# A change to a kernel

A Trainium2 kernel in raw Bass. Each change is traced through the code before it is run; then its result is given, and at the end why.

## The inputs

From the reference program:

~~~python
kernel_name = 'mk_decoder_postln_d2_seqx_r8_df1e29'
~~~

The reference program's inputs, by name, type and shape:

~~~text
x: float32 [1, 1024, 128]
ctx_1024: float32 [1, 6404, 128]
mask_BxS2_ik0: int32 [1, 6404]
L0_attn_W_qkv: float32 [384, 128]
L0_attn_W_out: float32 [128, 128]
L0_xattn_Wq: float32 [128, 128]
L0_xattn_bq: float32 [128]
L0_xattn_Wk: float32 [128, 128]
L0_xattn_bk: float32 [128]
L0_xattn_Wv: float32 [128, 128]
L0_xattn_bv: float32 [128]
L0_xattn_Wo: float32 [128, 128]
L0_xattn_bo: float32 [128]
L0_ffn_Wqkv: float32 [6, 128, 3072]
L0_ffn_q_scale: float32 [6, 64]
L0_ffn_k_scale: float32 [6, 64]
L0_ffn_Wo: float32 [6, 1024, 128]
L0_ffn_ln_g: float32 [6, 128]
L0_ffn_ln_b: float32 [6, 128]
L0_ffn_W1: float32 [6, 128, 682]
L0_ffn_b1: float32 [6, 682]
L0_ffn_W2: float32 [6, 341, 128]
L0_ffn_b2: float32 [6, 128]
L1_attn_qkv_w: float32 [384, 128]
L1_attn_q_norm_w: float32 [8]
L1_attn_q_norm_b: float32 [8]
L1_attn_k_norm_w: float32 [8]
L1_attn_k_norm_b: float32 [8]
L1_attn_proj_w: float32 [128, 128]
L1_attn_proj_b: float32 [128]
L1_xattn_Wq: float32 [128, 1024]
L1_xattn_Wk: float32 [128, 1024]
L1_xattn_Wv: float32 [128, 1024]
L1_xattn_Wo: float32 [1024, 128]
L1_xattn_bo: float32 [128]
L1_ffn_w_gate: float32 [384, 128]
L1_ffn_w_up: float32 [384, 128]
L1_ffn_w_down: float32 [128, 384]
~~~

## The kernel

This version passes the check below. Parts that the changes do not touch are left out, as marked.

~~~python
from contextlib import ExitStack
import numpy as np
import concourse.bass as bass
from concourse import mybir
F32 = mybir.dt.float32
F32R = mybir.dt.float32r
BF16 = mybir.dt.bfloat16
ALU = mybir.AluOpType
ACT = mybir.ActivationFunctionType
AX = mybir.AxisListType
P = 128
T = 1024
D = 128
NTOK = T // P
BANK = 512
EPS = 1e-5
MASKED = -1e30
KEYS = 6404
SMALL_HEADS = 16
SMALL_DIM = D // SMALL_HEADS
GROUP = 64
WIN = 32
LDIM = 64
LHEADS = 16
LINNER = LHEADS * LDIM
LPAIRS = LHEADS // 2
SPAN = P + WIN
HID = int(D * 4 * 2 / 3)
HCH = [(0, 128), (128, 128), (256, HID - 256)]
QDIM = 384
QBLOCK = 32
ROUND = 1.5 * 2.0 ** 23
def at(i, per, c):
    return c if i is None else i * per + c
def runs(tiles):
    out = []
    for n, (_, size) in enumerate(tiles):
        if out and out[-1][0] == size:
            out[-1] = (size, out[-1][1], n + 1)
        else:
            out.append((size, n, n + 1))
    return out
class Scope:
    def __init__(self, nc, ctx, tag):
        self.nc, self.ctx, self.tag = nc, ctx, tag
        self.sems = []
        ctx.callback(self.clear_semaphores)
    def clear_semaphores(self):
        if self.sems:
            self.nc.clear_and_free_semaphores(self.sems)
            self.nc.all_engine_barrier()
    def sb(self, name, shape, dt=F32):
        return self.ctx.enter_context(self.nc.sbuf_tensor(f"{self.tag}_{name}", shape, dt))
    def ps(self, name, shape, dt=F32):
        return self.ctx.enter_context(self.nc.psum_tensor(f"{self.tag}_{name}", shape, dt))
    def sem(self, name):
        self.sems.append(self.nc.alloc_semaphore(f"{self.tag}_{name}"))
        return self.sems[-1]
class Norm:
# ... lines 60 to 89 left out
    def vector(self, dve, i=None, gain=None, shift=None):
        dve.wait_ge(self.mean_done, at(i, 1, 1))
        dve.tensor_tensor(self.dev[:], self.z[:], self.psum[:], ALU.subtract).then_inc(self.dev_done, 1)
        dve.wait_ge(self.std_done, at(i, 1, 1))
        dve.reciprocal(self.inv[:], self.inv[:]).then_inc(self.inv_done, 1)
        dve.wait_ge(self.spread_done, at(i, 1, 1))
        if gain is None:
            dve.tensor_tensor(self.out[:], self.dev[:], self.psum[:], ALU.mult).then_inc(self.done, 1)
        else:
            dve.scalar_tensor_tensor(out=self.dev[:], in0=self.dev[:], scalar=gain, in1=self.psum[:],
                                     op0=ALU.mult, op1=ALU.mult).then_inc(self.gain_done, 1)
            dve.wait_ge(self.gain_done, at(i, 1, 1))
            dve.tensor_scalar(self.out[:], self.dev[:], shift, None, ALU.add).then_inc(self.done, 1)
    def scalar(self, act, i=None):
        act.wait_ge(self.dev_done, at(i, 1, 1))
        act.activation(self.sq[:], self.dev[:], ACT.Square).then_inc(self.sq_done, 1)
        act.wait_ge(self.var_done, at(i, 1, 1))
        act.activation(self.inv[:], self.psum[:, 0:NTOK], ACT.Sqrt, bias=self.eps[:, 0:1]).then_inc(self.std_done, 1)
# ... lines 108 to 113 left out
        def _(sp):
            sp.dma_start(g.xT[:], A["xT"]).then_inc(loaded, 16)
            sp.dma_start(g.ident[:], A["ident"]).then_inc(loaded, 16)
            sp.wait_ge(loaded, 32)
        @block.vector
        def _(dve):
            dve.memset(g.mean_mat[:], 1.0 / D)
            dve.memset(g.eps[:], EPS)
def linear_attention_stage(nc, A, g):
    BUCKET = 64
    NB = T // BUCKET
    with ExitStack() as ctx:
# ... lines 126 to 135 left out
        sums = s.sb("sums", [P, NB, D + 1])
# ... lines 137 to 168 left out
        def _(sp):
            sp.dma_start(w_qkv[:], A["W_qkvT"]).then_inc(loaded, 16)
            sp.dma_start(w_out[:], A["W_outT"]).then_inc(loaded, 16)
            sp.dma_start(same_head[:], A["same_head"]).then_inc(loaded, 16)
# ... lines 173 to 229 left out
        def _(dve):
            n_link = [0]
            def linked(ins):
                n_link[0] += 1
                ins.then_inc(link, 1)
                dve.wait_ge(link, n_link[0])
            dve.memset(v[:, :, D:D + 1], 1.0).then_inc(ones_set, 1)
            linked(dve.memset(sums[:, 0, :], 0.0))
            for t in range(NTOK):
                dve.wait_ge(kv_done, 2 * (t + 1))
                linked(dve.tensor_reduce(peak[:], heads(qkv_ps[:, t % 2, 0:D]), AX.X, ALU.max))
                dve.tensor_tensor(heads(q[:, t, :]), heads(qkv_ps[:, t % 2, 0:D]),
                                  peak[:].unsqueeze(2).to_broadcast([P, SMALL_HEADS, SMALL_DIM]),
                                  ALU.subtract).then_inc(q_shifted, 1)
                dve.wait_ge(q_exp, t + 1)
                linked(dve.tensor_reduce(total[:], heads(q[:, t, :]), AX.X, ALU.add))
# ... lines 246 to 258 left out
            mask = same_head[:].unsqueeze(1).to_broadcast([P, NB, D])
            dve.tensor_tensor(mats[:, :, 0, :], sums[:, :, 0:D], mask, ALU.mult).then_inc(mats_done, 1)
            dve.tensor_tensor(mats[:, :, 1, :], sums[:, :, D:D + 1].to_broadcast([P, NB, D]), mask,
                              ALU.mult).then_inc(mats_done, 1)
# ... lines 263 to 272 left out
def masked_attention_stage(nc, A, g):
    NCH = A["mask_rows"].shape[0]
    G, H = D // GROUP, GROUP // SMALL_DIM
    HEADS = G * H
    NT = BANK // P
    TILES = HEADS * NT
    SCALE = SMALL_DIM ** -0.5
    with ExitStack() as outer:
# ... lines 281 to 292 left out
        BK, BV = 2 * P + GROUP + 1, 2 * P + GROUP + 2
# ... lines 294 to 310 left out
            def _(sp):
                for to, src in ((mask[:], A["mask_rows"]), (consts[:], A["chunk_consts"]),
                                (w[:], A["L0_xattn_w"].rearrange("o p n -> p o n")),
                                (w_o[0:GROUP], A["L0_xattn_wo"].rearrange("o p n -> p o n")),
                                (bias_o[:], A["L0_xattn_bo"]), (head_rows[:], A["head_rows"]),
                                (peak_rows[:], A["peak_rows"])):
                    sp.dma_start(to, src).then_inc(loaded, 16)
            @block.tensor
            def _(pe):
                pe.wait_ge(loaded, 16 * 7)
                for n in range(G):
                    for h in range(2):
                        last = pe.matmul(q_ps[:, n, cols(h)], w[:, n, 0:P], g.xT[:, cols(h)], start=True, stop=True)
                    last.then_inc(q_done, 1)
                pe.wait_ge(flag_done, 1)
                pe.matmul(small[0:NCH, 0:1], consts[:, 0:NCH], flag[:], start=True, stop=True).then_inc(place_ps, 1)
                pe.wait_ge(pick_done, 1)
                pe.matmul(small2[0:1, 0:NCH], consts[:, 2 * NCH:2 * NCH + 1], pick[:], start=True, stop=True)
                pe.matmul(small2[0:1, NCH:NCH + 1], consts[:, 2 * NCH + 1:2 * NCH + 2], flag[:],
                          start=True, stop=True, skip_group_check=True).then_inc(list_ps, 1)
            @block.scalar
            def _(act):
                for n in range(G):
                    act.wait_ge(q_done, n + 1)
                    act.activation(q_hi[:, n, :], q_ps[:, n, :], ACT.Identity, bias=w[:, n, BK - 1:BK])\
                       .then_inc(hi_done, 1)
            @block.gpsimd
            def _(pool):
                pool.memset(q_lm[GROUP:P, :, :].bitcast(F32), 0.0)
                pool.memset(w_o[GROUP:P, :, :], 0.0)
# ... lines 341 to 343 left out
                def linked(ins):
                    n_link[0] += 1
                    ins.then_inc(link, 1)
                    dve.wait_ge(link, n_link[0])
# ... lines 348 to 364 left out
        def chunk(eng, a):
            c = eng.value_load(chunk_list[0:1, bass.ds(a, 1)], min_val=0, max_val=NCH - 1)
            return c, eng.snap(c * BANK)
        with ExitStack() as ctx:
# ... lines 369 to 378 left out
            S = {n: s.sem(n) for n in names}
            NS = HEADS * NTOK // 2
            block = ctx.enter_context(nc.Block())
            @block.sync
            def _(sp):
                with sp.Fori(0, count(sp)) as a:
                    c, start = chunk(sp, a)
                    sp.wait_ge(S["lo_done"], a * (G + 1) + 1)
                    sp.dma_start(keys[:], A["ctxT"][:, bass.ds(start, BANK)]).then_inc(S["loaded"], 16)
                    sp.dma_start(m_int[:], A["mask_rows"][bass.ds(c, 1), :]).then_inc(S["loaded"], 16)
            @block.tensor
            def _(pe):
                pe.wait_ge(S["set_up"], 1)
                with pe.Fori(0, count(pe)) as a:
                    pe.wait_ge(S["loaded"], a * 32 + 32)
                    for n in range(G):
                        pe.matmul(k_ps[:, n, :], w[:, n, P:2 * P], keys[:], start=True, stop=True)\
                          .then_inc(S["k_done"], 1)
                    pe.wait_ge(S["lo_done"], a * (G + 1) + (G + 2))
                    for hd in range(HEADS):
                        pe.wait_ge(S["q_done"], a * HEADS + (hd + 1))
# ... lines 400 to 410 left out
            def _(act):
                with act.Fori(0, count(act)) as a:
                    for n in range(G):
                        act.wait_ge(S["k_done"], a * G + (n + 1))
                        act.activation(k_hl[:, n, :], k_ps[:, n, :], ACT.Identity, bias=w[:, n, BK:BK + 1])\
                           .then_inc(S["hi_done"], 1)
            @block.vector
            def _(dve):
                dve.memset(m_one[:], 1.0)
                dve.memset(m_row[:], 0.0).then_inc(S["set_up"], 1)
                dve.sem_inc(S["lo_done"], 1)
                with dve.Fori(0, count(dve)) as a:
                    for n in range(G):
                        dve.wait_ge(S["hi_done"], a * G + (n + 1))
                        dve.scalar_tensor_tensor(out=k_hl[GROUP:P, n, :], in0=k_ps[GROUP:P, n, :],
                                                 scalar=w[GROUP:P, n, BK:BK + 1], in1=k_hl[GROUP:P, n, :],
                                                 op0=ALU.add, op1=ALU.subtract).then_inc(S["lo_done"], 1)
                    dve.wait_ge(S["loaded"], a * 32 + 32)
                    dve.tensor_scalar(m_row[0:1, :], m_int[:], 0.0, MASKED, ALU.is_equal, ALU.mult)\
                       .then_inc(S["lo_done"], 1)
                    for hd in range(HEADS + 1):
                        if hd < HEADS:
# ... lines 433 to 450 left out
        with ExitStack() as ctx:
# ... lines 452 to 461 left out
            p_full = s.sb("p_full", [P, 2, T])
            p_hi = s.sb("p_hi", [P, 2, T], F32R)
            p_lo = s.sb("p_lo", [P, 2, T], F32R)
            sums = s.sb("sums", [P, G, T])
# ... lines 466 to 472 left out
            S = {n: s.sem(n) for n in names}
# ... lines 474 to 477 left out
            def _(sp):
                with sp.Fori(0, count(sp)) as a:
                    c, start = chunk(sp, a)
                    sp.wait_ge(S["proj_done"], a * (2 * G) + 1)
                    sp.dma_start(keys[:], A["ctxT"][:, bass.ds(start, BANK)]).then_inc(S["loaded"], 16)
                    sp.dma_start(m_int[:], A["mask_cols"][:, bass.ds(c * NT, NT)]).then_inc(S["loaded"], 16)
            @block.tensor
            def _(pe):
# ... lines 486 to 492 left out
                with pe.Fori(0, count(pe)) as a:
                    pe.wait_ge(S["loaded"], a * 32 + 32)
                    pe.wait_ge(S["exp_done"], a * TILES + 1)
                    pe.wait_ge(S["acc_free"], a * HEADS + 1)
                    for n in range(G):
# ... lines 498 to 506 left out
                    for x in range(TILES + 2):
                        hd, j = x // NT, x % NT
                        if x < TILES:
                            if j == 0:
                                pe.wait_ge(S["q_done"], a * HEADS + (hd + 1))
                            if x >= 2:
                                pe.wait_ge(S["exp_done"], a * TILES + x)
                            key = slice(j * P, (j + 1) * P)
                            for h in range(2):
# ... lines 516 to 520 left out
                        if x >= 2:
                            hd, j = (x - 2) // NT, (x - 2) % NT
                            pe.wait_ge(S["lo_done"], a * TILES + (x - 1))
                            for h in range(2):
                                last = pe.matmul(acc[:, hd % 2, cols(h)], v_h1[:, hd // H, j, :],
                                                 p_lo[:, x % 2, cols(h)], start=False, stop=(j == NT - 1),
                                                 skip_group_check=True)
                            last.then_inc(S["pv_lo_done"], 1)
                        if 1 <= x < TILES + 1:
                            hd, j = (x - 1) // NT, (x - 1) % NT
# ... lines 531 to 549 left out
            def _(act):
# ... lines 551 to 554 left out
                act.sem_inc(S["exp_done"], 1)
                with act.Fori(0, count(act)) as a:
# ... lines 557 to 564 left out
                    for x in range(TILES):
                        act.wait_ge(S["s_ps"], a * TILES + (x + 1))
                        if x >= 2:
                            act.wait_ge(S["pv_hi_done"], a * TILES + (x - 1))
                            act.wait_ge(S["lo_done"], a * TILES + (x - 1))
                        src = sc[:, 2 * (x % 2):2 * (x % 2) + 2, :]
                        for to, sem in ((p_hi, "exp_hi_done"), (p_full, "exp_done")):
# ... lines 572 to 575 left out
            def _(pool):
                cells = ((k_h1[GROUP:P], 0.0), (v_l0[:, :, :, GROUP:P], 0.0), (v_h1[:, :, :, GROUP:P], 1.0),
                         (k_h1[GROUP:GROUP + H], 1.0))
                for n, (ap, value) in enumerate(cells):
                    if n:
                        pool.wait_ge(S["pool_set"], n)
                    pool.memset(ap.bitcast(F32), value).then_inc(S["pool_set"], 1)
                pool.wait_ge(S["pool_set"], len(cells))
                pool.sem_inc(S["set_up"], 1)
            @block.vector
            def _(dve):
# ... lines 587 to 592 left out
                with dve.Fori(0, count(dve)) as a:
                    dve.wait_ge(S["loaded"], a * 32 + 32)
                    dve.tensor_scalar(m_key[:], m_int[:], 0.0, -3e38, ALU.is_equal, ALU.mult)
                    def head_queries(hd):
                        if hd >= 2:
                            dve.wait_ge(S["s_ps"], a * TILES + NT * (hd - 1))
                        dve.tensor_scalar(q_head[:, hd % 2, :], q_hi[:, hd // H, :],
                                          head_rows[:, hd % H:hd % H + 1], None, ALU.mult)
                        dve.tensor_scalar(q_low[:, hd % 2, :], q_lm[:, hd // H, :],
                                          peak_rows[:, hd % H:hd % H + 1], None, ALU.mult).then_inc(S["q_done"], 1)
                    for n in range(G):
                        dve.wait_ge(S["hi_done"], a * (2 * G) + (n + 1))
                        dve.tensor_copy(k_h1[0:GROUP, n, :], k_hl[0:GROUP, n, :])
                        dve.scalar_tensor_tensor(out=k_hl[GROUP:P, n, :], in0=sc[GROUP:P, n, :],
                                                 scalar=w[GROUP:P, n, BK:BK + 1], in1=k_hl[GROUP:P, n, :],
                                                 op0=ALU.add, op1=ALU.subtract).then_inc(S["proj_done"], 1)
                    for n in range(G):
                        dve.wait_ge(S["proj_ps"], a * (2 * G) + (G + n + 1))
# ... lines 611 to 615 left out
                    for n in range(G):
                        dve.wait_ge(S["hi_done"], a * (2 * G) + (G + n + 1))
                        dve.tensor_tensor(v_l0[:, n, :, 0:GROUP], v_full[:, n, :, :], v_h1[:, n, :, 0:GROUP],
                                          ALU.subtract).then_inc(S["proj_done"], 1)
                    def evacuate(hd):
                        dve.wait_ge(S["pv_lo_done"], a * TILES + NT * (hd + 1))
                        dve.wait_ge(S["acc_free"], a * HEADS + (hd + 1))
                        dve.scalar_tensor_tensor(out=sums[:, hd // H, :], in0=acc[:, hd % 2, :],
                                                 scalar=head_rows[:, hd % H:hd % H + 1], in1=sums[:, hd // H, :],
                                                 op0=ALU.mult, op1=ALU.add).then_inc(S["acc_free"], 1)
                    for hd in range(HEADS):
                        if hd + 1 < HEADS:
                            head_queries(hd + 1)
                        for j in range(NT):
                            x = hd * NT + j
                            dve.wait_ge(S["exp_done"], a * TILES + (x + 2))
                            if x >= 2:
                                dve.wait_ge(S["pv_lo_done"], a * TILES + (x - 1))
                            dve.tensor_tensor(p_lo[:, x % 2, :], p_full[:, x % 2, :], p_hi[:, x % 2, :],
                                              ALU.subtract).then_inc(S["lo_done"], 1)
                            if j == 2 and hd:
                                evacuate(hd - 1)
                    evacuate(HEADS - 1)
                    dve.wait_ge(S["acc_free"], a * HEADS + (HEADS + 1))
                inv = (y[0:GROUP, :], p_full[0:GROUP, 0, :])
                for n in range(G):
                    last = dve.reciprocal(inv[n], sums[GROUP:P, n, :])
                last.then_inc(S["inv_done"], 1)
                dve.wait_ge(S["inv_done"], 1)
                for n in range(G):
                    last = dve.tensor_tensor(o[0:GROUP, n, :], sums[0:GROUP, n, :],
                                             inv[n], ALU.mult)
                last.then_inc(S["o_done"], 1)
                dve.wait_ge(S["o_done"], 1)
                dve.wait_ge(S["y_ps"], 1)
                dve.scalar_tensor_tensor(out=y[:], in0=acc[:, 0, :], scalar=bias_o[:, 0:1], in1=g.xT[:],
                                         op0=ALU.add, op1=ALU.add).then_inc(S["z_done"], 1)
                norm.vector(dve)
def full_attention_stage(nc, A, g, name, N, scale, q_src, k_src=None, v_src=None, first=0, G=16, shared=False):
    last_head = first + G == A[name + "_w"].shape[0]
    from_context = k_src is None
    chunks = [(c, min(BANK, N - c)) for c in range(0, N, BANK)]
    tiles = [(c, min(P, N - c)) for c in range(0, N, P)]
    NT, NCH, PER = len(tiles), len(chunks), BANK // P
    chunk_tiles = [tiles[PER * c:PER * c + PER] for c in range(NCH)]
    def schedule(sums, fills, ends):
        steps = [[] for _ in range(NT + 4)]
        if ends:
            steps[0] += [("U", 0, 0)]
            steps[2] += [("I", 0, 0), ("I", 1, 0)]
            steps[3] += [("Y", 0, 0)]
            steps[4] += [("Y", 1, 0)]
        if fills:
            steps[1] += [("Q", 0, 0)]
            steps[3] += [("Q", 1, 0)]
            if shared and sums:
                for n in range(NCH * NTOK):
                    steps[4 + n // 4] += [("M", n // NTOK, n % NTOK)]
            for c in [] if shared and sums else range(NCH):
                start = min(PER * c + PER, NT)
                steps[start].insert(0, ("K", c, 0))
                steps[start + 1] += [("M", c, 0), ("M", c, 1)]
                steps[start + 2] += [("V", c, 0), ("M", c, 2), ("M", c, 3)]
                steps[start + 3] += [("M", c, 4), ("M", c, 5)]
                steps[min(start + 4, NT + 3)] += [("M", c, 6), ("M", c, 7)]
            steps[NT if shared and sums else NT + 3] += [("T", 0, 0), ("T", 1, 0)]
        x, out = 0, []
        for step in steps:
            out.append([(x + n, *item) for n, item in enumerate(step)])
            x += len(step)
        return out, x
    parts = [(False, True, False), (True, True, True), (True, False, True), (False, False, True)]
    tables = [schedule(*p) for p in parts]
    X0, X1, X2 = (t[1] for t in tables[:3])
    projected = [max([x + 1 for step in t[0] for x, kind, _, _ in step if kind == "Y"], default=0) for t in tables]
    HI = 2 + 2 * NCH
    HI1 = 2 if shared else HI
    LOOPS = G - 1
    with ExitStack() as ctx:
        s = Scope(nc, ctx, f"{name}{first}")
        if from_context:
            k_src = v_src = s.sb("ctxT", [P, N])
        w = s.sb("w", [P, 3 * P])
        w_o = s.sb("w_o", [P, P])
        bias_o = s.sb("bias_o", [P, 1])
        k_hl = s.sb("k_hl", [P, N], F32R)
        k_h1 = s.sb("k_h1", [P, N], F32R)
        v_hl = s.sb("v_hl", [P, NT, P], F32R)
        next_hh = s.sb("next_hh", [P, T], F32R)
        next_lo = s.sb("next_lo", [GROUP, T], F32R)
        q_hh = s.sb("q_hh", [P, T], F32R)
        q_lm = s.sb("q_lm", [P, T], F32R)
        p_full = s.sb("p_full", [P, 3, T])
        p_hi = s.sb("p_hi", [P, 2, T], F32R)
        p_lo = s.sb("p_lo", [P, 2, T], F32R)
        part = s.sb("part", [P, 2, NTOK])
        top = s.sb("top", [P, NTOK])
        one = s.sb("one", [P, 1])
        p_sum = s.sb("p_sum", [P, T])
        whole = s.sb("whole", [P, T])
        inv = s.sb("inv", [P, NTOK])
        o = s.sb("o", [P, T])
        y = g.y
        sc = s.ps("sc", [P, 4, BANK])
        acc = s.ps("acc", [P, T])
        ring = s.ps("ring", [P, 2, BANK])
        names = ("consts", "set_up", "pool_set", "w_loaded", "wo_loaded", "ctx_loaded", "ring_ps", "ring_free",
                 "hi_done", "copy_done", "top_done", "inv_done", "q_copied", "s_ps", "exp_hi_done", "exp_done",
                 "lo_done", "sum_done", "pv_hi_done", "pv_lo_done", "acc_copied", "y_sum")
        S = {n: s.sem(n) for n in names}
        norm = Norm(s, "ln", y, g.xT, g, acc, S["y_sum"], 0,
                    work=(p_full[:, 0, :], p_full[:, 1, :]))
        block = ctx.enter_context(nc.Block())
        cols = lambda h: slice(h * BANK, (h + 1) * BANK)
        def run(eng, body):
            body(None, *parts[0], tables[0][0], 0, 0)
            with eng.Fori(0, LOOPS) as i:
                body(i, *parts[1], tables[1][0], X0, 0)
            body(None, *parts[2], tables[2][0], X0 + LOOPS * X1, LOOPS)
            body(None, *parts[3], tables[3][0], X0 + LOOPS * X1 + X2, G)
        def turn(i, per, before, c):
            return before + c if i is None else i * per + (before + c)
        @block.sync
        def _(sp):
            sp.dma_start(w[:], A[name + "_w"][first]).then_inc(S["w_loaded"], 16)
            sp.dma_start(bias_o[:], A[name + "_bo"]).then_inc(S["consts"], 16)
            for half in range(2):
                sp.dma_start(w_o[half * GROUP:(half + 1) * GROUP, :], A[name + "_wo"][first])\
                  .then_inc(S["wo_loaded"], 16)
            for c, width in chunks if from_context else []:
                sp.dma_start(k_src[:, c:c + width], A["ctxT"][:, c:c + width]).then_inc(S["ctx_loaded"], 16)
                sp.wait_ge(S["ctx_loaded"], 16 * (c // BANK + 1))
# ... lines 748 to 761 left out
        def _(pe):
            pe.wait_ge(S["set_up"], 2)
            def body(i, sums, fills, ends, steps, x0, h0):
                n = lambda per, c: turn(i, per, h0 * per, c)
                r = lambda x: turn(i, X1, x0, x)
                if sums:
                    pe.wait_ge(S["q_copied"], n(1, 1))
                    pe.wait_ge(S["ring_free"], r(0))
                    pe.wait_ge(S["copy_done"], NCH if shared else n(NCH, NCH))
                def item(x, kind, c, t):
                    b = (x0 + x) % 2
                    if x0 + x >= 2:
                        pe.wait_ge(S["ring_free"], r(x - 1))
                    if kind == "Q":
                        if c == 0:
                            pe.wait_ge(S["w_loaded"], turn(i, 16, 0 if i is None else 16, 16))
                        last = pe.matmul(ring[:, b, :], w[:, 0:P], q_src[:, cols(c)], start=True, stop=True)
                    elif kind == "K":
# ... lines 780 to 794 left out
                    elif kind == "T":
                        if c == 0:
                            pe.wait_ge(S["top_done"], turn(i, NCH, 0 if i is None else NCH, NCH))
                        for m in range(4):
                            last = pe.matmul(ring[:, b, m * P:(m + 1) * P],
# ... lines 800 to 819 left out
                for j, items in enumerate(steps):
# ... lines 821 to 823 left out
                    if sums and j < NT:
                        c, size = tiles[j]
                        if j >= 2:
                            pe.wait_ge(S["exp_done"], n(NT, j - 1))
                        for h in range(2):
                            to = sc[0:size, 2 * (j % 2) + h, :]
# ... lines 830 to 832 left out
                    if sums and 2 <= j < NT + 2:
                        t = j - 2
                        c, size = tiles[t]
                        pe.wait_ge(S["lo_done"], n(NT, t + 1))
                        for h in range(2):
                            last = pe.matmul(acc[:, cols(h)], v_hl[0:size, t, :], p_lo[0:size, t % 2, cols(h)],
                                             start=False, stop=(t == NT - 1), skip_group_check=True)
                        last.then_inc(S["pv_lo_done"], 1)
                    for it in items[split:split + 1]:
                        item(*it)
# ... lines 843 to 858 left out
        def _(act):
            act.wait_ge(S["set_up"], 2)
            def body(i, sums, fills, ends, steps, x0, h0):
                n = lambda per, c: turn(i, per, h0 * per, c)
                r = lambda x: turn(i, X1, x0, x)
                hi = [0]
                def item(x, kind, c, t):
# ... lines 866 to 871 left out
                    elif kind == "K":
                        lo, width = chunks[c]
                        act.activation(k_hl[:, lo:lo + width], ring[:, b, 0:width], ACT.Copy)\
                           .then_inc(S["hi_done"], 1)
                        act.wait_ge(S["hi_done"], turn(i, HI1, 0 if i is None else HI, hi[0]))
                        act.activation(k_h1[0:GROUP, lo:lo + width], k_hl[0:GROUP, lo:lo + width], ACT.Copy)\
                           .then_inc(S["copy_done"], 1)
# ... lines 879 to 884 left out
                for j, items in enumerate(steps):
# ... lines 886 to 888 left out
                    if sums and j < NT:
# ... lines 890 to 892 left out
                        if j >= 2:
                            act.wait_ge(S["pv_hi_done"], n(NT, j - 1))
                            act.wait_ge(S["lo_done"], n(NT, j - 1))
                        if j == 0 or j >= 3:
                            act.wait_ge(S["sum_done"], n(NT, max(j - 1, 1)))
# ... lines 898 to 900 left out
                    if sums and j == NT + 1:
                        act.wait_ge(S["pv_lo_done"], n(NT, NT))
                        act.activation(whole[:], acc[:], ACT.Copy).then_inc(S["acc_copied"], 1)
                    if fills and j == NT:
                        act.wait_ge(S["ring_ps"], r(items[0][0] + 1))
                        act.activation(q_hh[:], next_hh[:], ACT.Copy)
                        act.activation(q_lm[0:GROUP, :], next_lo[:], ACT.Copy).then_inc(S["q_copied"], 1)
# ... lines 908 to 913 left out
        def _(pool):
# ... lines 915 to 922 left out
            pool.sem_inc(S["sum_done"], 1)
            def body(i, sums, fills, ends, steps, x0, h0):
                if not sums:
                    return
                n = lambda per, c: turn(i, per, h0 * per, c)
                for j, (c, size) in enumerate(tiles):
                    p = p_full[0:size, j % 3, :]
                    pool.wait_ge(S["exp_done"], n(NT, j + 1))
                    if j == 0:
                        pool.wait_ge(S["ring_ps"], turn(i, X1, x0, 1))
                        ins = pool.tensor_tensor(p_sum[:], p, one[:].to_broadcast([P, T]), ALU.mult)
                    else:
                        pool.wait_ge(S["sum_done"], n(NT, j + 1))
                        ins = pool.tensor_tensor(p_sum[0:size, :], p_sum[0:size, :], p, ALU.add)
                    ins.then_inc(S["sum_done"], 1)
            run(pool, body)
        @block.vector
        def _(dve):
# ... lines 941 to 945 left out
            if first == 0:
                dve.tensor_scalar(y[:], g.xT[:], bias_o[:, 0:1], None, ALU.add).then_inc(S["y_sum"], 1)
            else:
                dve.sem_inc(S["y_sum"], 1)
            def body(i, sums, fills, ends, steps, x0, h0):
                n = lambda per, c: turn(i, per, h0 * per, c)
                r = lambda x: turn(i, X1, x0, x)
                fill = lambda per, c: turn(i, per, 0 if i is None else per, c)
                hi = 0
                for j, items in enumerate(steps):
                    for x, kind, c, t in items:
                        b = (x0 + x) % 2
                        if kind in "QKV":
                            hi += 1
                            dve.wait_ge(S["hi_done"], turn(i, HI1, 0 if i is None else HI, hi))
                        else:
                            dve.wait_ge(S["ring_ps"], r(x + 1))
                        if kind == "Q":
                            last = dve.tensor_tensor(next_lo[:, cols(c)], ring[0:GROUP, b, :],
                                                     next_hh[0:GROUP, cols(c)], ALU.subtract)
                        elif kind == "K":
                            lo, width = chunks[c]
                            key = slice(lo, lo + width)
                            last = dve.tensor_tensor(k_hl[GROUP:P, key], ring[GROUP:P, b, 0:width],
                                                     k_hl[GROUP:P, key], ALU.subtract)
                        elif kind == "V":
                            for size, lo, up in runs(chunk_tiles[c]):
                                src = ring[0:size, b, lo * P:up * P].rearrange("p (t e) -> p t e", e=P)
                                at_tile = slice(PER * c + lo, PER * c + up)
                                last = dve.tensor_tensor(v_hl[0:size, at_tile, GROUP:P], src[:, :, 0:GROUP],
                                                         v_hl[0:size, at_tile, 0:GROUP], ALU.subtract)
                        elif kind == "M":
                            width = chunks[c][1]
                            if t == 0 and c >= 2:
                                dve.wait_ge(S["top_done"], fill(NCH, c - 1))
                            last = dve.tensor_reduce(part[:, c % 2, t:t + 1], ring[:, b, 0:width], AX.X, ALU.max)
                        elif kind == "T":
                            last = dve.tensor_scalar(q_lm[GROUP:GROUP + 1, cols(c)], ring[GROUP:GROUP + 1, b, :],
                                                     -1.0, None, ALU.mult)
                        elif kind == "U":
                            dve.reciprocal(inv[:], ring[:, b, 0:NTOK]).then_inc(S["inv_done"], 1)
                            dve.wait_ge(S["inv_done"], n(1, 1))
                            dve.sem_inc(S["ring_free"], 1)
                            last = None
                        elif kind == "I":
                            if c == 0:
                                dve.wait_ge(S["acc_copied"], n(1, 1))
                            last = dve.tensor_tensor(o[:, cols(c)], whole[:, cols(c)], ring[:, b, :], ALU.mult)
                        elif kind == "Y":
                            dve.wait_ge(S["y_sum"], n(2, 1 + c))
                            dve.tensor_tensor(y[:, cols(c)], y[:, cols(c)], ring[:, b, :], ALU.add)\
                               .then_inc(S["y_sum"], 1)
                            dve.wait_ge(S["y_sum"], n(2, 2 + c))
                            dve.sem_inc(S["ring_free"], 1)
                            last = None
                        if last is not None:
                            last.then_inc(S["ring_free"], 1)
                        if kind == "M" and t == NTOK - 1:
                            dve.wait_ge(S["ring_free"], r(x + 1))
                            if c == 0:
                                last = dve.tensor_copy(top[:], part[:, 0, :])
                            else:
                                dve.wait_ge(S["top_done"], fill(NCH, c))
                                last = dve.tensor_tensor(top[:], top[:], part[:, c % 2, :], ALU.max)
                            last.then_inc(S["top_done"], 1)
                    if sums and j < NT:
                        c, size = tiles[j]
                        dve.wait_ge(S["exp_done"], n(NT, j + 1))
                        if j >= 2:
                            dve.wait_ge(S["pv_lo_done"], n(NT, j - 1))
                        dve.tensor_tensor(p_lo[0:size, j % 2, :], p_full[0:size, j % 3, :], p_hi[0:size, j % 2, :],
                                          ALU.subtract).then_inc(S["lo_done"], 1)
            run(dve, body)
            if last_head:
                norm.vector(dve)
def small_heads_prologue(nc, A, g):
    HD = SMALL_HEADS * 2
    with ExitStack() as ctx:
        s = Scope(nc, ctx, "pre")
        w_qk = s.sb("w_qk", [P, 2 * D])
        gain = s.sb("gain", [P, 2 * D])
        shift = s.sb("shift", [P, 2 * D])
        qk = s.sb("qk", [P, NTOK, 2 * D])
        sq = s.sb("sq", [P, NTOK, 2 * D])
        mean = s.sb("mean", [P, NTOK * HD])
        std = s.sb("std", [P, NTOK * HD])
        kmean = s.sb("kmean", [P, 1])
        qk_ps = s.ps("qk_ps", [P, 4, BANK])
        tr_ps = s.ps("tr_ps", [P, 2 * T])
        loaded = s.sem("loaded")
        qk_done = s.sem("qk_done")
        link = s.sem("link")
        dev_done = s.sem("dev_done")
        sq_done = s.sem("sq_done")
        var_done = s.sem("var_done")
        std_done = s.sem("std_done")
        normed = s.sem("normed")
        tr_done = s.sem("tr_done")
        block = ctx.enter_context(nc.Block())
        heads = lambda ap: ap.rearrange("p t (h e) -> p (t h) e", e=SMALL_DIM)
        spread = lambda ap: ap.unsqueeze(2).to_broadcast([P, NTOK * HD, SMALL_DIM])
        @block.sync
        def _(sp):
            sp.dma_start(w_qk[:], A["L1_w_qkT"]).then_inc(loaded, 16)
            sp.dma_start(gain[:], A["L1_gain"]).then_inc(loaded, 16)
            sp.dma_start(shift[:], A["L1_shift"]).then_inc(loaded, 16)
        @block.tensor
        def _(pe):
            pe.wait_ge(loaded, 48)
            for t in range(NTOK):
                pe.matmul(qk_ps[:, t // 2, (t % 2) * 2 * D:(t % 2 + 1) * 2 * D], g.xT[:, t * P:(t + 1) * P],
                          w_qk[:], start=True, stop=True, skip_group_check=True).then_inc(qk_done, 1)
            pe.wait_ge(normed, 1)
            for a in range(2):
                for t in range(NTOK):
                    last = pe.transpose(tr_ps[:, a * T + t * P:a * T + (t + 1) * P], qk[:, t, a * D:(a + 1) * D],
                                        g.ident[:])
                last.then_inc(tr_done, 1)
        @block.scalar
        def _(act):
            act.wait_ge(dev_done, 1)
            act.activation(sq[:], qk[:], ACT.Square).then_inc(sq_done, 1)
            act.wait_ge(var_done, 1)
            act.activation(std[:], std[:], ACT.Sqrt, bias=g.eps[:, 0:1], scale=1.0 / SMALL_DIM).then_inc(std_done, 1)
        @block.vector
        def _(dve):
            n_link = [0]
            def linked(ins):
                n_link[0] += 1
                ins.then_inc(link, 1)
                dve.wait_ge(link, n_link[0])
# ... lines 1077 to 1079 left out
            linked(dve.tensor_scalar(mean[:], mean[:], 1.0 / SMALL_DIM, None, ALU.mult))
            dve.tensor_tensor(heads(qk[:]), src, spread(mean[:]), ALU.subtract).then_inc(dev_done, 1)
            dve.wait_ge(sq_done, 1)
            dve.tensor_reduce(std[:], heads(sq[:]), AX.X, ALU.add).then_inc(var_done, 1)
# ... lines 1084 to 1096 left out
def local_stage(nc, A, g):
    L = A["L0_ffn_w"].shape[0]
    with ExitStack() as ctx:
# ... lines 1100 to 1137 left out
        S = {n: s.sem(n) for n in names}
# ... lines 1139 to 1143 left out
        NP = LPAIRS
        PR = (NTOK + 1) + 2 * NTOK
        TR = 4 + NP
        NH = len(HCH)
# ... lines 1148 to 1171 left out
        PAIRS = NP * NTOK
        def prepare_tensor(t):
            v_items = [("v", 0), ("v", 1)] if t == 0 else [("v", t + 1)]
            return {-4: ([("k", t)], []), -1: ([("q", t)], []), 2: (v_items, []), 6: ([], ["k"]), 7: ([], ["q"])}
        def preparing(step):
            t = step // NP + 1
            return [(u, step - NP * (u - 1)) for u in (t, t + 1) if 0 <= u < NTOK and step - NP * (u - 1) >= -4]
# ... lines 1179 to 1191 left out
        def attention(pairs, prepare):
            for step in range(-NP - 4, PAIRS + 6):
                if step >= 0:
                    pairs(step)
                for t, p in preparing(step):
                    prepare(t, p)
        @block.tensor
        def _(pe):
            pe.wait_ge(S["setup"], 4)
            with pe.Fori(0, L) as i:
                pe.wait_ge(loaded["w_qkv"], i * 16 + 16)
                pe.wait_ge(S["xs_done"], i * 2 + 1)
                def prepare(t, p):
                    products, transposes = prepare_tensor(t).get(p, ([], []))
                    for kind, u in products:
# ... lines 1207 to 1210 left out
                        elif kind == "v" or u:
                            pe.wait_ge(S["v_done"], i * (NTOK + 1) + (u if kind == "v" else u + 1))
                        lhs = xs[:, u * P:(u + 1) * P] if kind == "v" else xs[:, WIN + u * P:WIN + (u + 1) * P]
                        off = {"q": 0, "k": LINNER, "v": 2 * LINNER}[kind]
# ... lines 1215 to 1230 left out
                def pairs(step):
                    x = step
                    if x < PAIRS:
# ... lines 1234 to 1236 left out
                        if x >= 2:
                            pe.wait_ge(S["exp_done"], i * PAIRS + (x - 1))
                        pe.matmul(sc[:, x % 2, 0:2 * SPAN], qT[:, t % 2, p, :],
                                  k_pair[:, t % 3, p, :, :], start=True, stop=False)
# ... lines 1241 to 1292 left out
        def _(act):
            act.wait_ge(S["setup"], 4)
            with act.Fori(0, L) as i:
# ... lines 1296 to 1332 left out
                def pairs(step):
                    x = step
                    if x < PAIRS:
                        act.wait_ge(S["max_done"], i * PAIRS + (x + 1))
                        for c in range(2):
                            last = act.activation(probs[:, x % 4, c, :], sc[:, x % 2, c * SPAN:(c + 1) * SPAN],
                                                  ACT.Exp, bias=peak[:, x % 4, c:c + 1],
                                                  accum_out=rsum[:, x % 4, c:c + 1])
                        last.then_inc(S["exp_done"], 1)
                    x = step - 3
                    if 0 <= x < PAIRS:
# ... lines 1344 to 1364 left out
            def make_tables(scales_before):
                pool.wait_ge(loaded["scales"], scales_before + 16)
                for n in range(4):
                    last = pool.tensor_tensor(tab[:, n, :, :], rope[:, n, :, :],
                                              scales[:, n, :].unsqueeze(1).to_broadcast([P, NTOK, LDIM]), ALU.mult)
                last.then_inc(S["tab_done"], 1)
            def layer(i):
                pool.wait_ge(S["tab_done"], i + 1)
                def prepare(t, p):
                    if p not in (3, 4):
                        return
                    w = 4 - p
                    pool.wait_ge(S["qk_done"], i * (2 * NTOK) + (kind_at(w, t) + 1))
                    x4 = lambda ap: ap.rearrange("p (h a e) -> p h a e", a=2, e=LDIM // 2)
                    for a in range(2):
                        tb = tab[:, 2 * w + 1, t, a * 32:(a + 1) * 32].unsqueeze(1).to_broadcast([P, LHEADS, 32])
                        last = pool.tensor_tensor(x4(sind[:, w, :])[:, :, a, :], x4(qk[:, w, :])[:, :, 1 - a, :],
                                                  tb, ALU.mult)
                    last.then_inc(S["sin_done"], 1)
                def pairs(step):
                    x = step - 1
                    if 0 <= x < PAIRS:
                        pool.wait_ge(S["inv_done"], i * PAIRS + (x + 1))
                        pool.tensor_tensor(probs[:, x % 4, :, :], probs[:, x % 4, :, :],
                                           rinv[:, x % 4, :].unsqueeze(2).to_broadcast([P, 2, SPAN]), ALU.mult)\
                            .then_inc(S["p_done"], 1)
# ... lines 1391 to 1398 left out
        def _(dve):
# ... lines 1400 to 1405 left out
            def shift_x():
                dve.tensor_copy(xs[0:64, WIN:WIN + T], g.xT[0:64, :])
                dve.tensor_copy(xs[64:P, WIN + 1:WIN + T], g.xT[64:P, 0:T - 1]).then_inc(S["xs_done"], 1)
            with dve.Fori(0, L) as i:
# ... lines 1410 to 1415 left out
                    def copy(w):
                        dve.wait_ge(S["sq_done"], at_n(w))
                        dve.tensor_copy(qk[:, w, :], pr[:]).then_inc(S["copy_done"], 1)
                    def sum_squares(w):
                        dve.wait_ge(S["sq_done"], at_n(w))
                        dve.tensor_reduce(ss[:, w, :], heads(sind[:, w, :]), AX.X, ALU.add).then_inc(S["ss_done"], 1)
                    def normalise(w):
                        dve.wait_ge(S["copy_done"], at_n(w))
                        dve.tensor_tensor(heads(qk[:, w, :]), heads(qk[:, w, :]),
                                          ss[:, w, :].unsqueeze(2).to_broadcast([P, LHEADS, LDIM]), ALU.mult)\
                           .then_inc(S["qk_done"], 1)
                    def times_cos(w):
                        dve.wait_ge(S["qk_done"], at_n(w))
                        if t:
                            dve.wait_ge(S["tr_ps"], i * (TR * NTOK) + (tr_at["qk"[w], t - 1, 1] + 1))
                        dve.tensor_tensor(heads(cosd[:, w, :]), heads(qk[:, w, :]),
                                          tab[:, 2 * w, t, :].unsqueeze(1).to_broadcast([P, LHEADS, LDIM]), ALU.mult)\
                           .then_inc(S["cos_done"], 1)
                    def plus_sin(w):
                        dve.wait_ge(S["cos_done"], at_n(w))
                        dve.wait_ge(S["sin_done"], at_n(w))
                        dve.tensor_tensor(cosd[:, w, :], cosd[:, w, :], sind[:, w, :], ALU.add)\
                           .then_inc(S["rot_done"], 1)
# ... lines 1439 to 1460 left out
                def pairs(step):
# ... lines 1462 to 1467 left out
                    if 0 <= x < PAIRS:
                        dve.wait_ge(S["exp_done"], i * PAIRS + (x + 1))
                        dve.reciprocal(rinv[:, x % 4, :], rsum[:, x % 4, :]).then_inc(S["inv_done"], 1)
                    x = step - 5
# ... lines 1472 to 1494 left out
def quantised_stage(nc, A, g):
    NQ = QDIM // P
    with ExitStack() as ctx:
# ... lines 1498 to 1514 left out
        S = {n: s.sem(n) for n in names}
# ... lines 1516 to 1518 left out
        def _(sp):
            for n, name in enumerate(("q_gate", "q_up", "q_down")):
                sp.dma_start(raw[:, n * QDIM:(n + 1) * QDIM], A[name]).then_inc(S["loaded"], 16)
            sp.wait_ge(norm.done, 1)
            sp.dma_start(A["outT"], x[:]).then_inc(S["stored"], 16)
            sp.wait_ge(S["stored"], 16)
# ... lines 1525 to 1551 left out
        def _(act):
            for n in range(3):
                act.wait_ge(S["tr_ps"], n + 1)
                act.activation(wT[:, n * NQ:(n + 1) * NQ, :],
                               tr[:, 0:NQ * P].rearrange("p (c o) -> p c o", o=P), ACT.Copy).then_inc(S["wT_done"], 1)
            act.wait_ge(S["sig_in"], 1)
            act.activation(sig[:], gate[:], ACT.Sigmoid).then_inc(S["sig_done"], 1)
            norm.scalar(act)
        @block.gpsimd
        def _(pool):
            for n in range(5):
                pool.wait_ge(S["top_in"], n + 1)
                pool.partition_all_reduce(top[:], part[:, 0:1], P, bass.bass_isa.ReduceOp.max)\
                    .then_inc(S["top_done"], 1)
# ... lines 1566 to 1568 left out
            def linked(ins):
                n_link[0] += 1
                ins.then_inc(S["link"], 1)
                dve.wait_ge(S["link"], n_link[0])
            def rounded(dst, src, factor, low, high, step_size):
                linked(dve.tensor_scalar(dst, src, factor, ROUND, ALU.mult, ALU.add))
                linked(dve.tensor_scalar(dst, dst, ROUND, low, ALU.subtract, ALU.max))
                linked(dve.tensor_scalar(dst, dst, high, step_size, ALU.min, ALU.mult))
            n_top = [0]
            def act_qdq(src, dst, axis):
                dve.tensor_reduce(part[:, 0:1], src, axis, ALU.max, apply_absolute_value=True)\
                   .then_inc(S["top_in"], 1)
                n_top[0] += 1
                dve.wait_ge(S["top_done"], n_top[0])
                linked(dve.tensor_scalar(step[:, 0:1], top[:], 1.0 / 32767.0, 1e-12, ALU.mult, ALU.max))
                linked(dve.reciprocal(step[:, 1:2], step[:, 0:1]))
                rounded(dst, src, step[:, 1:2], -32768.0, 32767.0, step[:, 0:1])
# ... lines 1586 to 1653 left out
                def _(sp):
                    sp.dma_start(A["outT"], g.xT[:]).then_inc(stored, 16)
                    sp.wait_ge(stored, 16)
def layouts(x):
# ... lines 1658 to 1679 left out
    def groups(n, wq, wk, wv, wo, extra=()):
        cols = lambda w, i: w[:, i * GROUP:(i + 1) * GROUP]
        packed = [np.concatenate([cols(wq, i), cols(wq, i), cols(wk, i), cols(wk, i), cols(wv, i)]
                                 + [e(i) for e in extra], axis=1) for i in range(n)]
        return np.stack(packed), wo.reshape(n, GROUP, D)
    col = lambda v: v.reshape(-1, 1)
    twice = lambda v, i: col(np.tile(v[i * GROUP:(i + 1) * GROUP], 2))
    bq, bk, bv = (x["L0_xattn_b" + n] for n in "qkv")
    a["L0_xattn_w"], a["L0_xattn_wo"] = groups(
        2, x["L0_xattn_Wq"], x["L0_xattn_Wk"], x["L0_xattn_Wv"], x["L0_xattn_Wo"],
        (lambda i: twice(bq, i), lambda i: twice(bk, i), lambda i: np.tile(bv[i * GROUP:(i + 1) * GROUP], (P, 1))))
# ... lines 1691 to 1694 left out
    def alone(w):
        out = np.zeros((D, D // GROUP, per, per, SMALL_DIM), np.float32)
        for h in range(per):
            out[:, :, h, h] = w.reshape(D, D // GROUP, per, SMALL_DIM)[:, :, h]
        return out.reshape(D, SMALL_HEADS * GROUP)
    def repeated(w):
        return np.repeat(w.reshape(D, D // GROUP, 1, GROUP), per, axis=2).reshape(D, SMALL_HEADS * GROUP)
# ... lines 1702 to 1707 left out
    for name, kind in (("L1_gain", "w"), ("L1_shift", "b")):
        a[name] = np.tile(np.concatenate([np.tile(x[f"L1_attn_{n}_norm_{kind}"], SMALL_HEADS) for n in "qk"]), (P, 1))
# ... lines 1710 to 1731 left out
    L = x["L0_ffn_Wqkv"].shape[0]
# ... lines 1733 to 1753 left out
def kernel(**inputs):
    import concourse.bacc as bacc
    from concourse.bass_utils import run_bass_kernel_spmd
    arrays = layouts(inputs)
    nc = bacc.Bacc("TRN2", target_bir_lowering=False, num_devices=1)
    A = {k: nc.dram_tensor(f"in_{k}", v.shape, mybir.dt.from_np(v.dtype), kind="ExternalInput").ap()
         for k, v in arrays.items()}
    A["outT"] = nc.dram_tensor("outT", (D, T), F32, kind="ExternalOutput").ap()
    decoder(nc, A, "ABCDEF")
    r = run_bass_kernel_spmd(nc, [{f"in_{k}": v for k, v in arrays.items()}], core_ids=[0])
    return np.ascontiguousarray(r.results[0]["outT"].T)[None]
~~~

## The check

Each version is built for the chip and then run in the instruction-level simulator with its race detector on. The run must end, and the outputs must be finite and agree with the reference within bounds. A version can fail by a data race, a semaphore race, a deadlock, NaN or inf, wrong values, a read of memory that it has not written, or a refusal by the build. The simulator fills memory that was never written with NaN and refuses most reads of bytes that still belong to an earlier tile.

## Change 1, to the kernel above

~~~diff
--- before.py
+++ after.py
@@ -1000,6 +1000,14 @@
                             last = None
                         if last is not None:
                             last.then_inc(S["ring_free"], 1)
+                    if sums and j < NT:
+                        c, size = tiles[j]
+                        dve.wait_ge(S["exp_done"], n(NT, j + 1))
+                        if j >= 2:
+                            dve.wait_ge(S["pv_lo_done"], n(NT, j - 1))
+                        dve.tensor_tensor(p_lo[0:size, j % 2, :], p_full[0:size, j % 3, :], p_hi[0:size, j % 2, :],
+                                          ALU.subtract).then_inc(S["lo_done"], 1)
+                    for x, kind, c, t in items:
                         if kind == "M" and t == NTOK - 1:
                             dve.wait_ge(S["ring_free"], r(x + 1))
                             if c == 0:
@@ -1008,13 +1016,6 @@
                                 dve.wait_ge(S["top_done"], fill(NCH, c))
                                 last = dve.tensor_tensor(top[:], top[:], part[:, c % 2, :], ALU.max)
                             last.then_inc(S["top_done"], 1)
-                    if sums and j < NT:
-                        c, size = tiles[j]
-                        dve.wait_ge(S["exp_done"], n(NT, j + 1))
-                        if j >= 2:
-                            dve.wait_ge(S["pv_lo_done"], n(NT, j - 1))
-                        dve.tensor_tensor(p_lo[0:size, j % 2, :], p_full[0:size, j % 3, :], p_hi[0:size, j % 2, :],
-                                          ALU.subtract).then_inc(S["lo_done"], 1)
             run(dve, body)
             if last_head:
                 norm.vector(dve)
~~~

### Trace

1. Hunk 1 (@@ -1000) adds two things inside DVE `body` of `full_attention_stage`. First, the `if sums and j < NT:` block (p_lo, p_full, p_hi; waits exp_done and pv_lo_done; inc lo_done) now follows the item loop directly. Second, a new `for x, kind, c, t in items:` loop now carries the "M"/`t == NTOK - 1` block (top, part; waits ring_free and top_done; inc top_done). Hunk 2 (@@ -1008) removes the p_lo block from its old place. Shapes, indices and thresholds are unchanged. The effect on order: `top` is updated after every item of a step and after p_lo, where before it followed its own M item.

2. Who waits on top_done? There are three waiters. DVE at M with `t == 0 and c >= 2` waits for `fill(NCH, c - 1)`. DVE at the merge itself waits for `fill(NCH, c)`. PE at T with c == 0 runs `pe.wait_ge(S["top_done"], turn(i, NCH, 0 if i is None else NCH, NCH))`. Each must be checked against the update's later place.

3. Does the first waiter stall? For PER = 4, chunk c-2's last M sits in step 4(c-2)+8 = 4c unless capped, and chunk c's M 0 sits in step start+1. A full chunk gives 4c+5; a short last chunk gives NT+1, at least 4c+2. The update at the end of step 4c is earlier in both cases, so `part[:, c % 2]` is merged before it is reused. No stall there.

4. Does the merge read a stale `part`? It still waits `S["ring_free"], r(x + 1)`, which the M reduce with index x reaches, and c > 0 waits for `fill(NCH, c)`. Loop variables are rebound by the second loop, so x, c and t belong to the M item. The p_lo block reassigns c, but the second loop overwrites it. This closes.

5. Does the p_lo move hurt? It keeps its waits `exp_done` n(NT, j+1) and, for j >= 2, `pv_lo_done` n(NT, j-1). It touches neither `part` nor `top`, and lo_done is raised once per tile as before.

6. Now the third waiter: can a T item share a step with the last M? Part 0 is `(False, True, False)`, so `shared and sums` is false for every call and the K/M/V schedule is used. The last chunk has start = `min(PER * c + PER, NT)` = NT. Its M 4 and 5 go to step NT+3, and its M 6 and 7 go to `steps[min(start + 4, NT + 3)]` = NT+3 as well. Then `steps[NT if shared and sums else NT + 3]` appends T 0 and T 1 to the same step.

7. By hand with N = 1024 (NT = 8, NCH = 2, 12 steps). Step 1: Q0 (x=0). Step 3: Q1 (1). Step 4: K0 (2). Step 5: M 0,1 (3,4). Step 6: V, M 2,3 (5-7). Step 7: M 4,5 (8,9). Step 8: K1, M 6,7 (10-12). Step 9: M 0,1 (13,14). Step 10: V, M 2,3 (15-17). Step 11: M 4-7 (18-21), T0 (22), T1 (23). At the end of step 8 the chunk 0 update raises top_done to 1.

8. Step 11 on DVE: M 7 (x=21) reduces into `part[:, 1, 7:8]` and raises ring_free to 22. The first loop goes on to T0. Its kind is not in "QKV", so DVE runs `dve.wait_ge(S["ring_ps"], r(x + 1))`, i.e. ring_ps >= 23. The second loop, with the chunk 1 merge into `top` and top_done = 2, has not been reached.

9. Step 11 on PE: T0 first meets ring_free >= r(21) = 21, which passes. It then waits top_done >= 0 + 2 with the semaphore at 1. The lines raising ring_ps are left out, but the ring protocol gives item x the count x+1, so the 23rd comes from T0's own transposes, which are behind this wait.

10. The cycle: DVE at T0 waits for PE's T0, and PE's T0 waits for the top_done increment that DVE issues only after the item loop. DVE runs its stream in order, so the increment is never reached. With sums false in part 0, no p_lo is involved. For other N the same step NT+3 holds both; NCH = 1 gives top_done 0 against 1.

11. Do the remaining parts matter? Unshared middle parts place M 7 and T in step NT+3 alike, but part 0 comes first. Shared parts put T in step NT and are not reached.

12. Weighing: reuse of `part`, the p_lo move and the rebinding all close. The T0 cycle is certain on every schedule, in the first part of the first full-attention call, ahead of any effect on values. The forecast is a hang: PE at top_done, DVE at ring_ps.

Verdict before the run: it deadlocks (chance of passing: 2 in 100).

### Result

The version deadlocked.

~~~text
DeadlockException: Deadlock detected!
simulate(): machine quiescent with 39 timeline(s) still parked — deadlock:
  core 0 I-15825: parked on SemWait { wait: SyncWait { sync_type: semaphore, id: 106, ant_name: Some("L1_attn0_ring_ps"), wait_mode: sem_ge_reg, wait_value: None, wait_reg: Some("SP_tmp_8130") }, receive_overhead_ns: 0 }
  core 0 I-15836: parked on SemWait { wait: SyncWait { sync_type: semaphore, id: 115, ant_name: Some("L1_attn0_exp_done"), wait_mode: sem_ge_reg, wait_value: None, wait_reg: Some("Pool_tmp_8790") }, receive_overhead_ns: 8 }
  core 0 I-8210: parked on SemWait { wait: SyncWait { sync_type: semaphore, id: 110, ant_name: Some("L1_attn0_top_done"), wait_mode: sem_ge_imm, wait_value: Some(2), wait_reg: None }, receive_overhead_ns: 29 }
  core 0 I-8653: parked on SemWait { wait: SyncWait { sync_type: semaphore, id: 113, ant_name: Some("L1_attn0_s_ps"), wait_mode: sem_ge_reg, wait_value: None, wait_reg: Some("Activation_tmp_8650") }, receive_overhead_ns: 4 }
[cut]
~~~

## Trying a fix

Steps 9 and 10 found this fault: I-8210 parked on `L1_attn0_top_done` with wait value 2 is the transposes' wait, NCH = 2. A repair must issue the last merge before DVE waits for T0, keeping deferral in steps that have a `p_lo` block.

~~~diff
--- before.py
+++ after.py
@@ -953,4 +953,12 @@
                 fill = lambda per, c: turn(i, per, 0 if i is None else per, c)
                 hi = 0
+                def merge(x, c):
+                    dve.wait_ge(S["ring_free"], r(x + 1))
+                    if c == 0:
+                        ins = dve.tensor_copy(top[:], part[:, 0, :])
+                    else:
+                        dve.wait_ge(S["top_done"], fill(NCH, c))
+                        ins = dve.tensor_tensor(top[:], top[:], part[:, c % 2, :], ALU.max)
+                    ins.then_inc(S["top_done"], 1)
                 for j, items in enumerate(steps):
                     for x, kind, c, t in items:
@@ -1001,4 +1009,6 @@
                         if last is not None:
                             last.then_inc(S["ring_free"], 1)
+                        if kind == "M" and t == NTOK - 1 and not (sums and j < NT):
+                            merge(x, c)
                     if sums and j < NT:
                         c, size = tiles[j]
@@ -1008,13 +1018,7 @@
                         dve.tensor_tensor(p_lo[0:size, j % 2, :], p_full[0:size, j % 3, :], p_hi[0:size, j % 2, :],
                                           ALU.subtract).then_inc(S["lo_done"], 1)
-                    for x, kind, c, t in items:
+                    for x, kind, c, t in items if sums and j < NT else []:
                         if kind == "M" and t == NTOK - 1:
-                            dve.wait_ge(S["ring_free"], r(x + 1))
-                            if c == 0:
-                                last = dve.tensor_copy(top[:], part[:, 0, :])
-                            else:
-                                dve.wait_ge(S["top_done"], fill(NCH, c))
-                                last = dve.tensor_tensor(top[:], top[:], part[:, c % 2, :], ALU.max)
-                            last.then_inc(S["top_done"], 1)
+                            merge(x, c)
             run(dve, body)
             if last_head:
~~~

T items sit in step NT or NT+3, where no `p_lo` block runs, so every merge there precedes T0 on DVE and `top_done` reaches NCH. In steps below NT with sums the merge still follows `p_lo`, whose waits do not depend on it. Each merge is issued exactly once, with its old waits. The remaining risk is an ordering that the race detector rejects in the deferred steps, which the hang kept from running; the kept waits make that unlikely. Chance of passing: 93 in 100.

The patched version passed the check.

The run confirms that the hang is gone and that the check finds no second fault in what the patch keeps of the change; a chip was not tried. The patch cures the fault without adding a wait. It gives up part of the change: where `sums and j < NT` is false, the merge is back beside its `M` item, so with N = 1024 and the unshared schedule nothing stays deferred. That the waits of `p_lo` do not depend on the merge rested partly on left-out lines, since the instructions that raise `exp_done` are not printed; the pass agrees with it.

## Why change 1 failed

The deciding rule is from the code: an increment placed after a wait on one queue cannot help meet that wait. Before the change the merge followed its `M` item inside the item loop, ahead of T. A chip would hang too, since the Trainium skill's PSUM page calls the VectorE queue strict FIFO and its hang page names unsatisfiable semaphore waits as a cause.

The trace in hindsight. Step 6 decided it by finding the last `M` items and T in one step; steps 7 to 10 counted it through, and their counts hold on a recount. Step 9 rested on left-out lines for the rise of `ring_ps`. The failing run settles NCH = 2 for `L1_attn0` and that PE stopped at its `top_done` wait; the DVE park at `ring_ps` stays likely. The patched version, which puts the last merge back ahead of T, passed, and this bears out the order named in step 10.

To carry over. When a semaphore increment is moved past a loop over work items, check whether any later item of the same loop, or any other instruction between the old place and the new one, waits, directly or through another engine, for that increment. Place the items by step number, including the capped last steps.
